# A change to a kernel

A Trainium2 kernel in Tile for eight cores. Each change is traced through the code before it is run; then its result is given, and at the end why.

## The inputs

From the reference program:

~~~python
kernel_name = 'mk_decoder_preln_d1_seqx_r2_029c3d'
~~~

The reference program's inputs, by name, type and shape, before any split over the cores:

~~~text
x: bfloat16 [4, 1024, 512]
ctx_1024: bfloat16 [4, 1024, 512]
L0_attn_Wqkv: bfloat16 [512, 1536]
L0_attn_bqkv: bfloat16 [1536]
L0_attn_Wout: bfloat16 [512, 512]
L0_attn_bout: bfloat16 [512]
L0_xattn_wq: bfloat16 [512, 512]
L0_xattn_bq: bfloat16 [512]
L0_xattn_wk: bfloat16 [512, 512]
L0_xattn_bk: bfloat16 [512]
L0_xattn_wv: bfloat16 [512, 512]
L0_xattn_bv: bfloat16 [512]
L0_xattn_wo: bfloat16 [512, 512]
L0_xattn_bo: bfloat16 [512]
L0_xattn_pos_bias: bfloat16 [1024, 1024]
L0_xattn_gamma: bfloat16 [512]
L0_xattn_beta: bfloat16 [512]
L0_xattn_w1: bfloat16 [512, 2048]
L0_xattn_b1: bfloat16 [2048]
L0_xattn_w2: bfloat16 [2048, 512]
L0_xattn_b2: bfloat16 [512]
L0_ffn_w1: bfloat16 [2048, 512]
L0_ffn_conv_w: bfloat16 [2048, 1, 3]
L0_ffn_conv_b: bfloat16 [2048]
L0_ffn_w2: bfloat16 [512, 2048]
~~~

## The kernel

This version passes the check below. Parts that the changes do not touch are left out, as marked.

~~~python
import math
import numpy as np
import concourse.tile as tile
from concourse import mybir, bass
from concourse.masks import make_identity
from concourse.libnrt import PhysicalAddress, get_dma_mask_from_physical, logical_to_physical_core_id
AF = mybir.ActivationFunctionType
ALU = mybir.AluOpType
AX = mybir.AxisListType
BF = mybir.dt.bfloat16
F16 = mybir.dt.float16
F32 = mybir.dt.float32
E = mybir.EngineType
G8 = [list(range(8))]
NH = 16
HALF = 512
EPS = 1e-5
B8 = ("core_a", "core_b", "hbm")
def input_shard_spec():
    return {
        "x": (("core_a", "core_b"), "hbm", None),
        "ctx_1024": (("core_a", "core_b"), "hbm", None),
        "L0_xattn_pos_bias": ("hbm", None),
        "L0_ffn_w1": (B8, None),
        "L0_ffn_w2": (None, B8),
    }
def _slopes():
    start = 2 ** (-2 ** (-(math.log2(NH) - 3)))
    return np.asarray([start**i for i in range(NH)], np.float32)
def _alibi_table():
    d = np.abs(np.arange(1024) - 511).astype(np.float32)
    return np.exp(-_slopes()[:, None] * d[None, :])
# ... lines 33 to 50 left out
class _Banks:
    AT = {"sc": 0, "acc0": 8192, "acc1": 10240, "mm": 12288, "ops0": 0, "ops1": 2048, "ops2": 4096, "ops3": 6144}
    AT.update({"b%d" % i: 2048 * i for i in range(8)})
    def __init__(self, pool):
        self.pool = pool
    def tile(self, shape, dt, name, tag=None, bufs=1):
        tag = tag or name
        return self.pool.tile(list(shape), dt, name=name, tag=tag, bufs=bufs, offset=self.AT[tag])
def weave(chains, skew):
    n = max(len(c) for c in chains) + skew * (len(chains) - 1)
    for t in range(n):
        for a, c in enumerate(chains):
            i = t - skew * a
            if 0 <= i < len(c) and c[i] is not None:
                c[i]()
def kernel(tc, ins, outs):
    with tc.manual_schedule(engines={E.PE, E.Activation, E.DVE, E.Pool}):
        _body(tc, ins, outs)
def _body(tc, ins, outs):
    import ml_dtypes
    from contextlib import ExitStack
    nc = tc.nc
    pe, dve, act, pool, sp = nc.tensor, nc.vector, nc.scalar, nc.gpsimd, nc.sync
    alib_d = nc.inline_tensor(_alibi_table().astype(ml_dtypes.bfloat16), name="alibi_tab")
    core_d = nc.inline_tensor(_core_table(), name="core_tab")
    hf_sp = sp.partition_id() % 2
    def mm(out, lhsT, rhs, start, stop, **kw):
        pe.matmul(out, lhsT=lhsT, rhs=rhs, start=start, stop=stop, skip_group_check=True, **kw)
    def p2p(cc, out, in_, sem, arm, rank):
        lg = arm.logical
        ph = logical_to_physical_core_id(lg - lg % 8 + rank, arm.node_id_4)
        tgt = PhysicalAddress.from_phys(ph, node_id=arm.node_id_4)
        cc.remote_dma(out, in_, remote_sem=sem, pid=tgt.pnc, routing_id=tgt.rid,
                      dma_engine_mask=get_dma_mask_from_physical(int(arm) % 128, ph))
    with ExitStack() as top:
        cp = top.enter_context(tc.sbuf_pool(name="const", bufs=1))
        rp0 = top.enter_context(tc.sbuf_pool(name="rp0", bufs=1, side="right"))
        midst = ExitStack()
        mp = midst.enter_context(tc.sbuf_pool(name="mid", bufs=1, side="right"))
        st_s = ExitStack()
        stp = st_s.enter_context(tc.sbuf_pool(name="start", bufs=1, side="right"))
        pa = ExitStack()
        ap_ = pa.enter_context(tc.sbuf_pool(name="attn", bufs=1))
        psA = _Banks(top.enter_context(tc.psum_pool(name="psA", bufs=1)))
        ident = cp.tile([128, 128], BF, name="ident")
        make_identity(nc, ident[:])
        nhalf = cp.tile([128, 1], F32, name="nhalf")
        pool.memset(nhalf[:], -0.5)
        warm = cp.tile([128, 512], BF, name="warm")
        dve.memset(warm[:].bitcast(F32), 0.0)
        wps = psA.tile([128, 2, 512], F32, name="wps", tag="sc", bufs=2)
        for i in range(14):
            mm(wps[:, 0, :], warm[:, 0:128], warm[:], True, True)
        x_t = mp.tile([128, 4, 512], BF, name="x_t")
        xv = ins["x"][0].rearrange("(g p) d -> p g d", p=128)
        for g in range(4):
            sp.dma_start(out=x_t[:, g, :], in_=xv[:, g, :])
        wqkv = stp.tile([128, 4, 1536], BF, name="wqkv")
# ... lines 109 to 111 left out
        vrow = cp.tile([60, 128], BF, name="vrow")
# ... lines 113 to 116 left out
        crow = cp.tile([16, 128, 3], BF, name="crow")
        act.dma_start(out=crow[:], in_=ins["L0_ffn_conv_w"].rearrange("(j p) o t -> j p (o t)", p=128))
        w1n = mp.tile([128, 2, 512], BF, name="w1n")
        sp.dma_start(out=w1n[:], in_=ins["L0_ffn_w1"].rearrange("(a p) d -> p a d", p=128))
        w2n = mp.tile([128, 4, 256], BF, name="w2n")
        sp.dma_start(out=w2n[:], in_=ins["L0_ffn_w2"].rearrange("(a p) d -> p a d", p=128))
        al = []
        def load_al(hp):
            t = ap_.tile([128, 2, 896], BF, name="al", bufs=4)
            src = bass.AP(alib_d[:].tensor, 1024 * 2 * hp, [[1, 128], [1024, 2], [1, 896]])
            sp.dma_start(out=t[:], in_=src)
            al.append(t)
        for hp in range(2):
            load_al(hp)
        ctab = cp.tile([128, 178], F32, name="ctab")
# ... lines 132 to 134 left out
        wout = mp.tile([128, 4, 512], BF, name="wout")
        sp.dma_start(out=wout[:], in_=ins["L0_attn_Wout"].rearrange("(c p) n -> p c n", p=128))
        pw = mp.tile([128, 4, 3, 128], BF, name="pw")
# ... lines 138 to 145 left out
        for nm in ("wk", "wq", "wv"):
            xw[nm] = mp.tile([128, 4, 512], BF, name="x_" + nm)
            sp.dma_start(out=xw[nm][:], in_=ins["L0_xattn_" + nm].rearrange("(c p) n -> p c n", p=128))
        ctxt = mp.tile([128, 4, 512], BF, name="ctxt")
        sp.dma_start(out=ctxt[:], in_=ins["ctx_1024"][0].rearrange("(g p) d -> p g d", p=128))
        rows = cp.tile([128, 2, 512], BF, name="rows")
        pool.memset(rows[:], 0.0)
        for k, nm in enumerate(("L0_xattn_b2", "L0_xattn_bv")):
            sp.dma_start(out=rows[0:1, k, :], in_=ins[nm].rearrange("(o n) -> o n", o=1))
        bo_b = cp.tile([128, 2, 512], BF, name="bo_b")
        for k in range(2):
            sp.dma_start(out=bo_b[:, k, :], in_=ins[("L0_attn_bout", "L0_xattn_bo")[k]].rearrange("(o n) -> o n", o=1).broadcast_to([128, 512]))
        gb_b = cp.tile([128, 2, 512], BF, name="gb_b")
        for k, nm in enumerate(("gamma", "beta")):
            sp.dma_start(out=gb_b[:, k, :], in_=ins["L0_xattn_" + nm].rearrange("(o n) -> o n", o=1).broadcast_to([128, 512]))
        ones_row = cp.tile([128, 128], BF, name="ones_row")
        dve.memset(ones_row[:], 1.0)
        onesf = cp.tile([128, 128], F32, name="onesf")
        dve.memset(onesf[:], 1.0)
        vpo = ap_.tile([128, 4, NH, 33], BF, name="vpo")
        dve.memset(vpo[:, :, :, 32:33], 1.0)
        vpr = ap_.tile([128, 4, NH, 33], BF, name="vpr")
        vps = ap_.tile([128, 4, NH, 33], BF, name="vps")
        ident32 = cp.tile([128, 128], F32, name="ident32")
        pool.tensor_copy(ident32[:], ident[:])
        mk = mp.tile([128, 3, 128], BF, name="mk")
        pool.memset(mk[:], 1.0)
        pool.affine_select(out=mk[:, 0, :], in_=mk[:, 0, :], pattern=[[1, 128]], compare_op=ALU.is_gt, fill=0.0, base=0, channel_multiplier=-1)
        pool.affine_select(out=mk[:, 2, :], in_=mk[:, 2, :], pattern=[[-1, 128]], compare_op=ALU.is_gt, fill=0.0, base=0, channel_multiplier=1)
        def ln_small(src, tag, nb=True):
            d = {}
            def s1():
                d["st"] = cp.tile([128, 6], F32, name="st", bufs=4)
                dve.bn_stats(d["st"][:], src())
            def s2():
                d["mv"] = cp.tile([128, 2], F32, name="mv", bufs=4)
                dve.bn_aggr(d["mv"][:], d["st"][:])
            def s3():
                d["ve"] = cp.tile([128, 1], F32, name="ve", bufs=4)
                dve.tensor_scalar(d["ve"][:], d["mv"][:, 1:2], EPS, None, ALU.add)
                d["rs"] = cp.tile([128, 1], F32, name="rs", bufs=4)
                pool.tensor_tensor(d["rs"][:], d["ve"][:], nhalf[:], ALU.pow)
            def s4():
                if nb:
                    d["nb"] = cp.tile([128, 1], F32, name="nb", bufs=4)
                    dve.scalar_tensor_tensor(d["nb"][:], d["mv"][:, 0:1], -1.0, d["rs"][:], ALU.mult, ALU.mult)
            return d, [s1, s2, s3, s4]
        xnT = stp.tile([128, 4, 512], BF, name="xnT")
        kTo = ap_.tile([128, 4, 512], BF, name="kTo")
        kTr = ap_.tile([128, 4, 512], BF, name="kTr")
        qT = ap_.tile([128, 4, 512], BF, name="qT")
        def ln1_chain(g):
            d, ch = ln_small(lambda: x_t[:, g, :], "a", nb=False)
            def norm():
                d["xn"] = stp.tile([128, 512], BF, name="xn", bufs=2)
                dve.tensor_scalar(d["xn"][:], x_t[:, g, :], d["mv"][:, 0:1], d["rs"][:], ALU.subtract, ALU.mult)
            def tp():
                pt = d["pt"] = psA.tile([128, 4, 128], BF, name="pt", tag="mm", bufs=2)
                for c in range(4):
                    pe.transpose(pt[:, c, :], d["xn"][:, 128 * c:128 * c + 128], ident[:])
            def ev():
                act.copy(xnT[:, :, 128 * g:128 * g + 128], d["pt"][:])
            return ch[:3] + [None, norm, tp, ev]
        weave([ln1_chain(g) for g in range(4)], 2)
        vcol = cp.tile([128, 60], F32, name="vcol")
        pt = psA.tile([128, 60], BF, name="ptv", tag="mm", bufs=2)
# ... lines 212 to 215 left out
        def proj(kind, j):
            d = {}
            def a(c0):
                def f():
                    if c0 == 0:
                        d["ps"] = psA.tile([128, 512], F32, name="ps", tag="mm", bufs=2)
                    for c in (c0, c0 + 1):
                        if kind == "v":
                            mm(d["ps"][:], xnT[:, c, 128 * j:128 * j + 128], wqkv[:, c, 1024:1536], c == 0, c == 3)
                        else:
                            o = 512 if kind == "k" else 0
                            mm(d["ps"][:], wqkv[:, c, o + 128 * j:o + 128 * j + 128], xnT[:, c, :], c == 0, c == 3)
                return f
            def e():
                if kind == "v":
                    dve.tensor_copy(vpo[:, j, :, 0:32], d["ps"][:].rearrange("p (h d) -> p h d", h=NH))
                else:
                    o, dst = (4, kTo) if kind == "k" else (0, qT)
                    if kind == "q" and j == 0:
                        act.activation(dst[:, j, :], d["ps"][:], AF.Identity, bias=bqk[:, o + j:o + j + 1])
                    else:
                        dve.tensor_scalar(dst[:, j, :], d["ps"][:], bqk[:, o + j:o + j + 1], None, ALU.add)
            return [a(0), a(2), e]
        for f in proj("k", 0) + proj("q", 0):
            f()
        wsum = cp.tile([128, 2], F32, name="wsum")
        junk = stp.tile([128, 1024], BF, name="junk")
        act.activation(junk[:], w1n[:].rearrange("p a b -> p (a b)"), AF.Abs, accum_out=wsum[:, 0:1])
        act.activation(junk[:], w2n[:].rearrange("p a b -> p (a b)"), AF.Abs, accum_out=wsum[:, 1:2])
        wsg = cp.tile([128, 8, 2], F32, name="wsg")
# ... lines 246 to 249 left out
        sched = defaultdict(list)
        def at(step, *fs):
            sched[step] += fs
        def onpe(f):
            f.pe = True
            return f
        for g in range(4):
            at(g, *proj("v", g))
        for i, (kd, j) in enumerate((("k", 1), ("q", 1), ("k", 2), ("k", 3), ("q", 2), ("q", 3))):
            fs = proj(kd, j)
            st0 = (4, 6, 8, 10, 12, 24)[i]
            at(st0, onpe(fs[0]))
            at(st0 + 1, onpe(fs[1]), fs[2])
        def xch(part):
            def f():
                js = slice(2 * part, 2 * part + 2)
                outs_ = [kTr[:, js, :]] + ([vpr[:]] if part == 0 else [])
                with tc.collective(replica_groups=G8, shared_outs=outs_, sems=2, stream="kv%d" % part) as cc:
                    for arm in tc.SwitchCoreId([E.Pool]):
                        r = arm.logical % 8
                        p2p(cc, kTr[:, js, :], kTo[:, js, :], cc.sems[0], arm, r ^ 1)
                        if part == 0:
                            p2p(cc, vpr[:], vpo[:], cc.sems[1], arm, r ^ 1)
                    cc.wait_inc(cc.sems[0], 16, acquire=[kTr[:, js, :]])
                    if part == 0:
                        cc.wait_inc(cc.sems[1], 16, acquire=[vpr[:]])
            return f
        at(6, xch(0), lambda: [vsc(g) for g in range(4)])
        at(12, xch(1))
        wmean = cp.tile([128, 2], F32, name="wmean")
        winv = cp.tile([128, 2], F32, name="winv")
        w1s = mp.tile([128, 4, 256], BF, name="w1s")
        w2s = mp.tile([128, 2, 512], F16, name="w2s")
        w1q = rp0.tile([128, 4, 8, 256], BF, name="w1q")
        w2q = cp.tile([128, 8, 2, 512], F16, name="w2q")
        noff = cp.tile([128, 128], F16, name="noff")
        pool.memset(noff[:], -1536.0)
        corr = cp.tile([128, 512], F32, name="corr")
        def corrf(i):
            def f():
                ps = bank()
                for k in range(8):
                    mm(ps[:], noff[:], w2q[:, 4 * i + k // 2, k % 2, :], k == 0, k == 7)
                wd["c", i] = ps
            return f
        def corre(i):
            if i == 0:
                dve.tensor_copy(corr[:], wd["c", i][:])
            else:
                dve.tensor_tensor(corr[:], corr[:], wd["c", i][:], ALU.add)
        wst = cp.tile([128, 2], F32, name="wst")
        wd = {}
        def wq0():
            dve.tensor_reduce(wst[:], wsg[:].rearrange("p r f -> p f r"), AX.X, ALU.add)
        def wq1():
            psw = psA.tile([128, 2], F32, name="psw", tag="mm", bufs=2)
            mm(psw[:], onesf[:], wst[:], True, True)
            dve.tensor_scalar(wmean[:], psw[:], 1.0 / (2048 * 512), 1e-5, ALU.mult, ALU.max)
            dve.reciprocal(winv[:], wmean[:])
        def wq2(k, part):
            def f():
                src = (w1n, w2n)[k][:].rearrange("p a b -> p (a b)")
                if part == 0:
                    wd[k] = mp.tile([128, 1024], F16, name="qt1", bufs=1)
                    dve.tensor_scalar(wd[k][:], src, winv[:, k:k + 1], 1536.0, ALU.mult, ALU.add)
                else:
                    dve.tensor_scalar(src, wd[k][:], 1536.0, -1.0, ALU.subtract, ALU.max)
                    dve.tensor_scalar(src, src, 1.0, None, ALU.min)
            return f
        def wtr(k):
            d = {}
            def a(i):
                def f():
                    if i == 0:
                        d["pt"] = psA.tile([128, 8, 128], BF, name="ptw", tag="mm", bufs=2)
                    for n in range(4 * i, 4 * i + 4):
                        src = w1n[:, n % 2, 128 * (n // 2):128 * (n // 2) + 128] if k == 0 else w2n[:, n % 4, 128 * (n // 4):128 * (n // 4) + 128]
                        pe.transpose(d["pt"][:, n, :], src, ident[:])
                return f
            def e():
                dst = w1s if k == 0 else w2s
                dve.tensor_copy(dst[:].rearrange("p a b -> p (a b)"), d["pt"][:].rearrange("p a b -> p (a b)"))
            return [a(0), a(1), e]
        def wbc():
            with tc.collective(replica_groups=G8, shared_outs=[w1q[:], w2q[:]], sems=1, stream="s1") as cc:
                i1 = cc.remote_dma_broadcast_einops(w1q[:], w1s[:], remote_sem=cc.sems[0], repeat="R p a f -> S p a R f")
                i2 = cc.remote_dma_broadcast_einops(w2q[:], w2s[:], remote_sem=cc.sems[0], repeat="R p a f -> S p R a f")
                cc.wait_inc(cc.sems[0], i1 + i2, acquire=[w1q[:], w2q[:]])
        gk = ctab[:, 98:162].rearrange("p (a h) -> p a h", a=4)
        fq = ctab[:, 34:98].rearrange("p (a h) -> p a h", a=4)
        def vsc(g):
            pool.tensor_tensor(vps[:, g, :, :], vpr[:, g, :, :], gk[:, g, :].unsqueeze(2).broadcast_to([128, NH, 33]), ALU.mult)
        ewT = cp.tile([128, 6, 3, 128], BF, name="ewT")
        cf8 = cp.tile([128, 512], BF, name="cf8")
        pool.memset(cf8[:], 0.0)
        wmx = cp.tile([128, 4], F32, name="wmx")
        cc_t = cp.tile([128, 4], F32, name="cc_t")
        c8 = cp.tile([128, 4, 8], BF, name="c8")
        def ew1():
            for a in range(4):
                pool.tensor_tensor(pw[:, a, :, :], pw[:, a, :, :], mk[:], ALU.mult)
            pool.tensor_scalar(pw[:, 0, 0, :], pw[:, 0, 0, :], ctab[:, 0:1], None, ALU.mult)
            pool.tensor_scalar(pw[:, 3, 2, :], pw[:, 3, 2, :], ctab[:, 1:2], None, ALU.mult)
        def ew2_(a):
            def f():
                dve.tensor_reduce(wmx[:, a:a + 1], pw[:, a, :, :].rearrange("p n j -> p (n j)"), AX.X, ALU.max)
            return f
        def ew2b():
            dve.tensor_scalar(wmx[:], wmx[:], 0.0, -1.0, ALU.max, ALU.mult)
            act.activation(cc_t[:], wmx[:], AF.Exp)
        ew2 = [ew2_(0), ew2_(1), ew2_(2), ew2_(3), ew2b]
        def ew3(a):
            def f():
                act.activation(pw[:, a, :, :], pw[:, a, :, :], AF.Exp, bias=wmx[:, a:a + 1])
                if a == 0:
                    pool.tensor_scalar(pw[:, 0, 0, :], pw[:, 0, 0, :], ctab[:, 0:1], None, ALU.mult)
                if a == 3:
                    pool.tensor_scalar(pw[:, 3, 2, :], pw[:, 3, 2, :], ctab[:, 1:2], None, ALU.mult)
            return f
        def ew4(a):
            d = {}
            def f():
                d["pt"] = psA.tile([128, 3, 128], BF, name="pt3", tag="mm", bufs=2)
                for n in range(3):
                    pe.transpose(d["pt"][:, n, :], pw[:, a, n, :], ident[:])
            def e():
                v = ewT[:, a, 2, :]
                dst = bass.AP(v.tensor, v.offset, [v.ap[0], [256, 3], [1, 128]])
                dve.tensor_copy(dst, d["pt"][:])
            return [f, e]
        def ew5a():
            dve.tensor_tensor(c8[:], ctab[:, 2:34].rearrange("p (a b) -> p a b", a=4), cc_t[:].unsqueeze(2).broadcast_to([128, 4, 8]), ALU.mult)
        def ew5b():
            pt = psA.tile([8, 4, 128], BF, name="pt4", tag="mm", bufs=2)
            for a in range(4):
                pe.transpose(pt[:, a, :], c8[:, a, :], ident[:])
            dve.tensor_copy(cf8[0:8, :], pt[:].rearrange("p a t -> p (a t)"))
        ew5 = [ew5a, ew5b]
        convwf = cp.tile([128, 3, 16], F32, name="convwf")
        dcv = cp.tile([128, 16, 3, 128], BF, name="dcv")
        def dcvf(i):
            def f():
                dve.tensor_scalar(dcv[:, i // 3, i % 3, :], ident[:], convwf[:, i % 3, i // 3:i // 3 + 1], None, ALU.mult)
            return f
        def misc2():
            pt = psA.tile([128, 3, 16], BF, name="ptc", tag="mm", bufs=2)
            for t in range(3):
                pe.transpose(pt[:, t, :], crow[:, :, t], ident[0:16, 0:16])
            dve.tensor_copy(convwf[:], pt[:])
        def al_rev(hp, g):
            v = al[hp][:, :, 128 * g:128 * g + 512]
            (p0, p1), (h0, h1), _ = v.ap
            return bass.AP(v.tensor, v.offset + 511, [[p0, p1], [h0, h1], [-1, 512]])
        ao = mp.tile([128, 4, 512], BF, name="ao")
        aoT = mp.tile([128, 4, 512], BF, name="aoT")
        isq = 1.0 / math.sqrt(32.0)
        at(0, ew1)
        at(13, wq0)
        at(14, wq1)
        for i, (k, p_) in enumerate(((0, 0), (0, 1), (1, 0), (1, 1))):
            at((16, 17, 18, 24)[i], wq2(k, p_))
        for k in range(2):
            fs = wtr(k)
            for i in range(3):
                at((21, 22, 24, 28, 29, 32)[3 * k + i], onpe(fs[i]) if i < 2 else fs[i])
        at(33, wbc)
        for i in range(5):
            at((25, 26, 32, 33, 34)[i], ew2[i])
        for a in range(4):
            at(36 + 2 * a, ew3(a))
            fs = ew4(a)
            at(41 + 2 * a, onpe(fs[0]))
            at(42 + 2 * a, fs[1])
        at(43, ew5[0])
        at(46, ew5[1])
        at(12, misc2)
        units = [(0, 0), (1, 0), (2, 0), (3, 0), (0, 1), (4, 0), (1, 1), (5, 0), (2, 1), (6, 0), (3, 1), (7, 0), (4, 1), (5, 1), (6, 1), (7, 1)]
        steps = [(hp, sd, g) for hp, sd in units for g in range(4)]
        accs, oss, pms = {}, {}, {}
        def aot(c):
            d = {}
            def f():
                d["pt"] = psA.tile([128, 4, 128], BF, name="pta", tag="mm", bufs=2)
                for a in range(4):
                    pe.transpose(d["pt"][:, a, :], ao[:, a, 128 * c:128 * c + 128], ident[:])
            def e():
                dve.tensor_scalar(aoT[:, c, :], d["pt"][:].rearrange("p a t -> p (a t)"), vcol[:, 8 + c:9 + c], None, ALU.add)
            return [f, e]
        def pv(i):
            hp, sd, g = steps[i]
            if g == 0:
                accs[hp, sd] = psA.tile([128, 4, 2, 33], F32, name="acc%d" % sd, bufs=1)
            acc, v = accs[hp, sd], (vpo, vps)[sd]
            for a in range(4):
                for r in range(2):
                    mm(acc[:, a, r, :], pms[i][:, r, 128 * a:128 * a + 128], v[:, g, 2 * hp + r, :], g == 0 and a == 0 and r == 0, g == 3)
            if g == 3:
                if sd == 0:
                    oss[hp] = ap_.tile([128, 4, 2, 33], F32, name="oS", bufs=5)
                    dve.tensor_copy(oss[hp][:], acc[:])
                else:
                    os_ = oss[hp]
                    tmp = ap_.tile([128, 4, 2, 33], F32, name="tmp", bufs=2)
                    dve.tensor_tensor(tmp[:], acc[:], fq[:, :, 2 * hp:2 * hp + 2].unsqueeze(3).broadcast_to([128, 4, 2, 33]), ALU.mult)
                    dve.tensor_tensor(os_[:], os_[:], tmp[:], ALU.add)
                    rc = ap_.tile([128, 4, 2], F32, name="rc", bufs=2)
                    dve.reciprocal(rc[:], os_[:, :, :, 32])
                    dve.tensor_tensor(ao[:, :, 64 * hp:64 * hp + 64].rearrange("p a (r d) -> p a r d", r=2), os_[:, :, :, 0:32],
                                      rc[:].unsqueeze(3).broadcast_to([128, 4, 2, 32]), ALU.mult)
                    if hp % 2 == 1:
                        fs = aot(hp // 2)
                        st0 = min(i + 7, 62) if hp < 7 else 99
                        at(st0, fs[0])
                        at(st0 + 1, fs[1])
        bones = ap_.tile([128, 4], BF, name="bones")
        sqs, sqf = {}, {}
        gm_ = ap_.tile([4, 3, 4], F32, name="gm_")
        vi = cp.tile([1, 1], mybir.dt.int32, name="vi")
        gd = {}
        def g_b():
            with nc.allow_low_precision("one term"):
                dve.tensor_reduce(bones[:], ident[:].rearrange("p (b j) -> p b j", b=4), AX.X, ALU.add)
        def g_sq(k, c):
            def f():
                src = (qT, kTo, kTr)[k]
                sqs[k, c] = ap_.tile([128, 512], BF, name="sqs", bufs=2)
                t = sqs[k, c]
                pool.tensor_tensor(t[:], src[:, c, :], src[:, c, :], ALU.mult)
            return f
        def g_fd(k, c):
            def f():
                t = sqs[k, c]
                dve.tensor_tensor(t[:, 0:256], t[:, 0:256], t[:, 256:512], ALU.max)
                sqf[k, c] = ap_.tile([128, 128], BF, name="sqf", bufs=4)
                dve.tensor_tensor(sqf[k, c][:], t[:, 0:128], t[:, 128:256], ALU.max)
            return f
        def g_mm(k, c):
            def f():
                ps = psA.tile([4, 128], F32, name="psg", tag="mm", bufs=2)
                mm(ps[:], bones[:], sqf[k, c][:], True, True)
                dve.tensor_reduce(gm_[:, k, c:c + 1], ps[:], AX.X, ALU.max)
            return f
        def g_v():
            a = ap_.tile([4, 4], F32, name="ga")
            dve.tensor_tensor(a[:], gm_[:, 1, :], gm_[:, 2, :], ALU.max)
            dve.tensor_tensor(a[:], a[:], gm_[:, 0, :], ALU.mult)
            b = ap_.tile([4, 4], F32, name="gb")
            dve.tensor_scalar(b[:], a[:], 40.0 * 40.0 * 32.0, -1.0, ALU.is_le, ALU.mult)
            gd["s"] = ap_.tile([4, 1], F32, name="gs")
            dve.tensor_reduce(gd["s"][:], b[:], AX.X, ALU.add)
        def g_w():
            ps = psA.tile([1, 1], F32, name="psv", tag="mm", bufs=2)
            mm(ps[:], onesf[0:4, 0:1], gd["s"][:], True, True)
            dve.tensor_scalar(vi[:], ps[:], 16.0, None, ALU.add)
        at(20, g_b)
        for a in range(4):
            at(27 + 2 * a, lambda a=a: pool.tensor_tensor(x_t[:, a, :], x_t[:, a, :], bo_b[:, 0, :], ALU.add))
        gs = (48, 49, 50, 51, 52, 53, 54, 55, 56, 57, 58, 59)
        for n in range(12):
            at(gs[n] - 6, g_sq(n // 4, n % 4))
            at(gs[n] - 3, g_fd(n // 4, n % 4))
            at(gs[n], onpe(g_mm(n // 4, n % 4)))
        at(61, g_v)
        at(62, g_w)
        def exact_attention():
            base = ap_.tile([128, 512], F16, name="xbase", tag="pm", bufs=4)
            pool.iota(base[:], pattern=[[-1, 512]], base=0, channel_multiplier=1, allow_small_or_imprecise_dtypes=True)
            sh = ap_.tile([128, 1], F32, name="xsh")
            dve.tensor_tensor(sh[:], ctab[:, 0:1], ctab[:, 1:2], ALU.subtract)
            dve.tensor_scalar(sh[:], sh[:], 512.0, None, ALU.mult)
            dist = ap_.tile([128, 2, 512], F16, name="xdist", tag="pm", bufs=4)
            with tc.For_i(0, 4, 1) as a:
                dve.tensor_copy(dist[:, 0, :], base[:])
                dve.tensor_scalar(dist[:, 1, :], base[:], sh[:], None, ALU.add)
                for sd in range(2):
                    dve.scalar_tensor_tensor(dist[:, sd, :], dist[:, sd, :], -1.0, dist[:, sd, :], ALU.mult, ALU.max)
                dve.tensor_scalar(base[:], base[:], 128.0, None, ALU.add)
                with tc.For_i(0, 4, 1) as j:
                    qj = ap_.tile([128, 128], BF, name="xqj", tag="sqf", bufs=4)
                    dve.tensor_copy(qj[:].rearrange("p (o t) -> p o t", o=1), qT[:, bass.ds(j, 1), bass.ds(a * 128, 128)])
                    kj = ap_.tile([128, 2, 512], BF, name="xkj", tag="pm", bufs=4)
                    vj = ap_.tile([128, 2, 4, 4, 33], BF, name="xvj", tag="al", bufs=4)
                    for sd in range(2):
                        dve.tensor_copy(kj[:, sd:sd + 1, :], (kTo, kTr)[sd][:, bass.ds(j, 1), :])
                        dve.tensor_copy(vj[:, sd, :, :, :], (vpo, vpr)[sd][:, :, bass.ds(j * 4, 4), :])
                    slj = ap_.tile([128, 4], F32, name="xsl", bufs=2)
                    dve.tensor_copy(slj[:], ctab[:, bass.ds(j * 4 + 162, 4)])
                    aoj = ap_.tile([128, 128], BF, name="xaoj", tag="sqf", bufs=4)
                    for h in range(4):
                        rr = 32 * h
                        sc = [psA.tile([128, 512], F32, name="xsc", tag="mm", bufs=2) for _ in range(2)]
                        th = [ap_.tile([128, 512], F32, name="xt", tag="pr", bufs=5) for _ in range(2)]
                        m_ = ap_.tile([128, 3], F32, name="xm", bufs=2)
                        for sd in range(2):
                            mm(sc[sd][:], qj[rr:rr + 32, :], kj[rr:rr + 32, sd, :], True, True, tile_position=(rr, 0))
                        for sd in range(2):
                            dve.scalar_tensor_tensor(th[sd][:], dist[:, sd, :], slj[:, h:h + 1], sc[sd][:], ALU.mult, ALU.add)
                            dve.tensor_reduce(m_[:, sd:sd + 1], th[sd][:], AX.X, ALU.max)
                        dve.tensor_tensor(m_[:, 2:3], m_[:, 0:1], m_[:, 1:2], ALU.max)
                        dve.tensor_scalar(m_[:, 2:3], m_[:, 2:3], -isq, None, ALU.mult)
                        p_ = ap_.tile([128, 8, 128], BF, name="xp", tag="pr", bufs=5)
                        for sd in range(2):
                            act.activation(p_[:, 4 * sd:4 * sd + 4, :].rearrange("p n k -> p (n k)"), th[sd][:], AF.Exp, bias=m_[:, 2:3], scale=isq)
                        pt = psA.tile([128, 8, 128], BF, name="xpt", tag="acc0", bufs=1)
                        for n in range(8):
                            pe.transpose(pt[:, n, :], p_[:, n, :], ident[:])
                        pT = ap_.tile([128, 8, 128], BF, name="xpT", tag="pr", bufs=5)
                        dve.tensor_copy(pT[:], pt[:])
                        acc = psA.tile([128, 33], F32, name="xacc", tag="acc1", bufs=1)
                        for n in range(8):
                            mm(acc[:], pT[:, n, :], vj[:, n // 4, n % 4, h, :], n == 0, n == 7)
                        rc = ap_.tile([128, 1], F32, name="xrc", bufs=2)
                        dve.reciprocal(rc[:], acc[:, 32:33])
                        dve.tensor_scalar(aoj[:, rr:rr + 32], acc[:, 0:32], rc[:], None, ALU.mult)
                    dve.tensor_copy(ao[:, bass.ds(a, 1), bass.ds(j * 128, 128)], aoj[:].rearrange("p (o d) -> p o d", o=1))
            for c in range(3):
                for f in aot(c):
                    f()
        LAG = 3
        for i, (hp, sd, g) in enumerate(steps):
            j, r0 = hp // 2, 2 * (hp % 2)
            kk = (kTo, kTr)[sd]
            sc = psA.tile([128, 2, 512], F32, name="sc", bufs=2)
            for r in range(2):
                rr = 32 * (r0 + r)
                mm(sc[:, r, :], kk[rr:rr + 32, j, 128 * g:128 * g + 128], qT[rr:rr + 32, j, :], True, True, tile_position=(rr, 0))
            pr = ap_.tile([128, 2, 512], BF, name="pr", bufs=5)
            act.activation(pr[:], sc[:], AF.Exp, scale=isq)
            for f in sched.pop(i, ()):
                f()
            if sd == 0:
                pm = ap_.tile([128, 2, 512], BF, name="pm", bufs=4)
                dve.tensor_tensor(pm[:], pr[:], al_rev(hp, g), ALU.mult)
                pms[i] = pm
                if g == 3 and hp + 4 < 8:
                    load_al(hp + 4)
            else:
                pms[i] = pr
            if i == 10:
                st_s.close()
            if i >= LAG:
                pv(i - LAG)
        ops = {}
        def mpre(i):
            for k in (2 * i, 2 * i + 1):
                ps = ops[k] = psA.tile([128, 512], F32, name="ops%d" % k)
                mm(ps[:], ident[:], x_t[:, k, :], True, False)
        for i in range(len(steps) - LAG, len(steps)):
            pv(i)
            if i >= len(steps) - 2:
                mpre(i - len(steps) + 2)
        viol = nc.values_load(vi[0:1, 0:1], min_val=0, max_val=16)
        with tc.If(viol > 0, preferred_fallthrough_block=True):
            exact_attention()
        sched.clear()
        pa.close()
        late = top.enter_context(tc.sbuf_pool(name="late", bufs=1, reuse_waits="tile"))
        bk, bq = [4], [4, 5, 6, 7, 4, 5, 7, 4, 6, 0, 1, 2, 3, 0, 1, 2, 3, 0, 1, 5, 7, 4, 6, 2, 5, 7, 4, 6, 3, 2, 0, 1, 3]
        def bank(shape=(128, 512), dt=F32):
            i = bq.pop(0) if bq else bk[0] % 8
            bk[0] = i + 1
            return psA.tile(list(shape), dt, name="mmb", tag="b%d" % i)
        wst_ = ExitStack()
        wp = wst_.enter_context(tc.sbuf_pool(name="wp", bufs=1, reuse_waits="tile"))
        af_s = ExitStack()
        bp = af_s.enter_context(tc.sbuf_pool(name="aft", bufs=1, reuse_waits="tile"))
        x1 = late.tile([128, 4, 512], F32, name="x1")
        x2 = late.tile([128, 4, 512], F32, name="x2")
        xqT = late.tile([128, 4, 512], BF, name="xqT")
        wo = wp.tile([128, 4, 512], BF, name="wo")
        sp.dma_start(out=wo[:], in_=ins["L0_xattn_wo"].rearrange("(c p) n -> p c n", p=128))
        w1 = wp.tile([128, 4, 2048], BF, name="w1")
        sp.dma_start(out=w1[:], in_=ins["L0_xattn_w1"].rearrange("(c p) n -> p c n", p=128))
        emN = wp.tile([128, 4, 512], BF, name="emN")
        embT = mp.tile([128, 4, 512], BF, name="embT")
        def op_chain(a):
            ts = slice(128 * a, 128 * a + 128)
            d = {}
            d["ps"] = ops[a]
            e, ch = ln_small(lambda: d["ps"][:], "b")
            def m0():
                for c in range(4):
                    mm(d["ps"][:], aoT[:, c, ts], wout[:, c, :], False, c == 3)
            def cpx():
                act.copy(x1[:, a, :], d["ps"][:])
            def norm():
                e["xn"] = bp.tile([128, 512], BF, name="xnb", bufs=2)
                act.activation(e["xn"][:], d["ps"][:], AF.Identity, bias=e["nb"][:], scale=e["rs"][:])
            def em():
                dve.tensor_tensor(emN[:, a, :], e["xn"][:], ctxt[:, a, :], ALU.add)
            def tp():
                e["pt"] = bank((128, 4, 128), BF)
                for c in range(4):
                    pe.transpose(e["pt"][:, c, :], emN[:, a, 128 * c:128 * c + 128], ident[:])
            def ev():
                (dve.tensor_copy if a % 2 else act.copy)(embT[:, :, ts], e["pt"][:])
            return [m0, ch[0], ch[1], ch[2], ch[3], norm] + [em], [tp, ev, cpx]
        opc = [op_chain(a) for a in range(4)]
# ... lines 648 to 653 left out
        def kmm(h):
            def f():
                hs_ = slice(256 * h, 256 * h + 256)
                for m in range(4):
                    if h == 0:
                        kps.append(bank())
                    for c in range(4):
                        mm(kps[m][:, hs_], xw["wk"][:, c, 128 * m:128 * m + 128], embT[:, c, hs_], h == 0 and c == 0, c == 3)
                    if h == 1:
                        dve.tensor_reduce(kmx[:, m:m + 1], kps[m][:], AX.X, ALU.max)
            return f
        kmx = cp.tile([128, 4], F32, name="kmx")
        sg = bp.tile([128, 4, 512], BF, name="sg")
        bqh = cp.tile([128, 4], F32, name="bqh")
        dve.tensor_scalar(bqh[:], bqx, 0.5, None, ALU.mult)
        qps = []
        def qmm(h):
            hs_ = slice(256 * h, 256 * h + 256)
            for m in range(4):
                if h == 0:
                    qps.append(bank())
                for c in range(4):
                    mm(qps[m][:, hs_], xw["wq"][:, c, 128 * m:128 * m + 128], embT[:, c, hs_], h == 0 and c == 0, c == 3)
                if h == 1:
                    act.activation(sg[:, m, :], qps[m][:], AF.Tanh, bias=bqh[:, m:m + 1], scale=0.5)
                    dve.tensor_scalar(sg[:, m, :], sg[:, m, :], 0.5, 0.5, ALU.mult, ALU.add)
        weave([opc[a][0] + [None] * (3 if a > 1 else 0) + opc[a][1] for a in range(4)] + [[None, corrf(0)] + [None] * 3 + [lambda: corre(0)], [None] * 6 + [kmm(0)]], 1)
        qmm(0)
        kmr = cp.tile([128, 4], F32, name="kmr")
# ... lines 683 to 687 left out
        oneh = bp.tile([128, 4, 4], BF, name="oneh")
# ... lines 689 to 691 left out
        xe = bp.tile([128, 4, 2, 512], BF, name="xe")
        xh = bp.tile([128, 2, 2, 512], BF, name="xh")
        pool.memset(xh[:], 0.0)
        s8 = bp.tile([128, 2, 512], BF, name="s8")
        pool.memset(s8[:], 0.0)
        BO = (0, 3, 1, 2)
        qmm(1)
        pvs = {}
        for b in BO:
            ps = pvs[b] = bank()
            for c in range(4):
                mm(ps[:], embT[:, c, 128 * b:128 * b + 128], xw["wv"][:, c, :], c == 0, False)
            mm(ps[:], ones_row[:], rows[:, 1, :], False, True)
        km = cp.tile([128, 4], F32, name="km")
        dve.tensor_tensor(km[:], kmx[:], kmr[:], ALU.max)
        dve.tensor_scalar(km[:], km[:], -1.0, None, ALU.mult)
        ekT = bp.tile([128, 4, 512], BF, name="ekT")
# ... lines 709 to 728 left out
        for k in (1, 0):
            spb = bank((4, 512))
            for i, b in enumerate(BO):
                mm(spb[:], oneh[:, b, :], xe[:, b, k, :], i == 0, i == 3)
            act.copy(s8[0:4, k, :], spb[:])
# ... lines 734 to 739 left out
            for m in range(4):
                ps = nd[m, k] = bank()
                ms = slice(128 * m, 128 * m + 128)
                for b in range(4):
                    lo, hi = max(0, b - 1), min(3, b + 1)
                    mm(ps[:, 128 * lo:128 * hi + 128], xe[:, b, k, ms], ewT[:, b + 1, lo - b + 1:hi - b + 2, :].rearrange("p n t -> p (n t)"), b == 0, False)
        for a in range(4):
            pool.tensor_tensor(emN[:, a, :], emN[:, a, :], bo_b[:, 1, :], ALU.add)
        for a in range(4):
            pool.tensor_tensor(x1[:, a, :], x1[:, a, :], gb_b[:, 1, :], ALU.add)
        yT = bp.tile([128, 4, 512], BF, name="yT")
        rds, tns, rdb = {}, {}, {}
        def yTf(m):
            dve.tensor_tensor(yT[:, m, :], tns[m][:], rdb[m], ALU.mult)
        for k in (1, 0):
            for m in range(4):
                ps = nd[m, k]
                ms = slice(128 * m, 128 * m + 128)
                mm(ps[:, 0:128], xh[:, 0, k, ms], ewT[:, 0, 2, :], False, False)
                mm(ps[:, 384:512], xh[:, 1, k, ms], ewT[:, 5, 0, :], False, False)
                mm(ps[:], s8[:, k, ms], cf8[:], False, True)
                if k == 1:
                    rds[m] = bp.tile([128, 512], F32, name="rd%d" % m)
# ... lines 763 to 767 left out
                else:
                    tns[m] = bp.tile([128, 512], BF, name="tn%d" % m)
# ... lines 770 to 774 left out
        aT = wp.tile([128, 4, 512], BF, name="aT")
        def half_t(src, pt, a):
            for c in range(4):
                pe.transpose(pt[c // 2][:, c % 2, 128 * (a % 2):128 * (a % 2) + 128], src[:, 128 * c:128 * c + 128], ident[:])
        hp_ = {}
        def wo_chain(a):
            ts = slice(128 * a, 128 * a + 128)
            d = {}
            e, ch = ln_small(lambda: d["ps"][:], "c")
            def m0():
                ps = d["ps"] = bank()
                for c in range(4):
                    mm(ps[:], yT[:, c, ts], wo[:, c, :], c == 0, False)
                mm(ps[:], ident[:], emN[:, a, :], False, True)
            def norm():
                e["zn"] = wp.tile([128, 512], BF, name="zn", bufs=4)
                act.activation(e["zn"][:], d["ps"][:], AF.Identity, bias=e["nb"][:], scale=e["rs"][:])
            def tp():
                if a % 2 == 0:
                    hp_[a // 2] = [bank((128, 2, 256), BF) for _ in range(2)]
                half_t(e["zn"], hp_[a // 2], a)
            def ev():
                if a % 2 == 1:
                    pt = hp_[a // 2]
                    for c in range(4):
                        dst = aT[:, c, 256 * (a // 2):256 * (a // 2) + 256]
                        if c < 2:
                            dve.tensor_scalar(dst, pt[0][:, c, :], gam_c[:, c:c + 1], bet_c[:, c:c + 1], ALU.mult, ALU.add)
                        else:
                            act.activation(dst, pt[1][:, c - 2, :], AF.Identity, bias=bet_c[:, c:c + 1], scale=gam_c[:, c:c + 1])
# ... lines 805 to 808 left out
        weave([woc[0][0] + [None] * 5 + woc[0][1], woc[1][0] + [None] * 2 + woc[1][1], woc[2][0], woc[3][0]], 4)
        af_s.close()
        midst.close()
        ff_s = ExitStack()
        fp1 = ff_s.enter_context(tc.sbuf_pool(name="ff1", bufs=1, reuse_waits="tile"))
        w2 = fp1.tile([128, 16, 512], BF, name="w2")
        sp.dma_start(out=w2[:], in_=ins["L0_xattn_w2"].rearrange("(c p) n -> p c n", p=128))
        h1T = fp1.tile([128, 16, 512], BF, name="h1T")
        for h in range(2):
            hs_ = slice(256 * h, 256 * h + 256)
            for m2 in range(8):
                if h == 0 and m2 in (4, 5):
# ... lines 821 to 833 left out
        def sm1(nm, n=1):
            return cp.tile([128, n], F32, name=nm, bufs=4)
        def f1_chain(a):
# ... lines 837 to 840 left out
            def m0():
                ps = d["ps"] = bank()
                mm(ps[:], ones_row[:], rows[:, 0, :], True, False)
                for c in range(4):
                    mm(ps[:, 128 * c:128 * c + 128], aT[:, c, ts], ident[:], False, False)
                for c in range(13):
                    mm(ps[:], h1T[:, c, ts], w2[:, c, :], False, False)
            def m1():
                for c in range(13, 16):
                    mm(d["ps"][:], h1T[:, c, ts], w2[:, c, :], False, c == 15)
            def gm():
                d["t1"] = fp1.tile([128, 512], BF, name="t1d", bufs=2)
                dve.scalar_tensor_tensor(d["t1"][:], d["ps"][:], e["mv"][:, 0:1], gb_b[:, 0, :], ALU.subtract, ALU.mult)
            def ad():
                dve.scalar_tensor_tensor(x2[:, a, :], d["t1"][:], e["rs"][:], x1[:, a, :], ALU.mult, ALU.add)
            def nm():
                d["nm"] = sm1("smn")
                dve.tensor_scalar(d["nm"][:], e2["mv"][:, 0:1], -1.0, None, ALU.mult)
            def ab():
                d["ab"] = fp1.tile([128, 512], F32, name="abx", bufs=2)
                act.activation(d["ab"][:], x2[:, a, :], AF.Abs, bias=d["nm"][:])
            def amx():
                d["am"] = sm1("am")
                dve.tensor_reduce(d["am"][:], d["ab"][:], AX.X, ALU.max)
            def sc1_():
                d["t"] = sm1("ivt")
                dve.tensor_scalar(d["t"][:], d["am"][:], e2["rs"][:], 1e-5, ALU.mult, ALU.max)
            def sc2_():
                d["r"] = sm1("ivr")
                dve.reciprocal(d["r"][:], d["t"][:])
                d["iv"] = sm1("iv")
                pool.tensor_scalar(d["iv"][:], d["t"][:], 1.0 / 127.0, None, ALU.mult)
                d["ivb"] = sm1("ivb")
                pool.tensor_scalar(d["ivb"][:], d["iv"][:], -1536.0, None, ALU.mult)
            def sc3_():
                d["s"] = sm1("sq")
                dve.scalar_tensor_tensor(d["s"][:], d["r"][:], 127.0, e2["rs"][:], ALU.mult, ALU.mult)
            def sc4_():
                d["b"] = sm1("sb")
                dve.tensor_scalar(d["b"][:], d["nm"][:], d["s"][:], 1536.0, ALU.mult, ALU.add)
            def q1():
                d["q16"] = fp1.tile([128, 512], F16, name="q16", bufs=3)
                act.activation(d["q16"][:], x2[:, a, :], AF.Identity, bias=d["b"][:], scale=d["s"][:])
            def q2():
                d["xq"] = fp1.tile([128, 512], BF, name="xq", bufs=4)
                act.activation(d["xq"][:], d["q16"][:], AF.Identity, bias=d["ivb"][:], scale=d["iv"][:])
            def tp():
                if a % 2 == 0:
                    hpq[a // 2] = [bank((128, 2, 256), BF) for _ in range(2)]
                half_t(d["xq"], hpq[a // 2], a)
            def ev():
                if a % 2 == 1:
                    for i, f in ((0, act.copy), (1, dve.tensor_copy)):
                        f(xqT[:, 2 * i:2 * i + 2, 256 * (a // 2):256 * (a // 2) + 256], hpq[a // 2][i][:])
# ... lines 895 to 897 left out
        SK = 8
        def w1q_l(c, m):
            return w1q[:, c, m // 2, 128 * (m % 2):128 * (m % 2) + 128]
        fq_s = ExitStack()
        fp0 = fq_s.enter_context(tc.sbuf_pool(name="ffnh", bufs=1, reuse_waits="tile", side="right"))
        hs = fp0.tile([128, 16, 514], BF, name="hs")
        def hmm(h, m0, m1, eng=None):
# ... lines 905 to 926 left out
        halr = fp0.tile([128, 2, 4], BF, name="halr")
        dve.memset(halr[:], 0.0)
        edge = fp0.tile([128, 2, 4], BF, name="edge")
# ... lines 930 to 939 left out
        hal = fp0.tile([128, 4, 2], BF, name="hal")
        def halo():
            dve.tensor_copy(hal[:], halr[:].rearrange("p s c -> p c s"))
            psh = bank((128, 16, 2))
            for m in range(16):
                for c in range(4):
                    mm(psh[:, m, :], w1q_l(c, m), hal[:, c, :], m == 0 and c == 0, c == 3)
            dve.tensor_scalar(hs[:, :, 0], psh[:, :, 0], wmean[:, 0:1], None, ALU.mult)
            dve.tensor_scalar(hs[:, :, 513], psh[:, :, 1], wmean[:, 0:1], None, ALU.mult)
# ... lines 949 to 952 left out
        wst_.close()
        fp = top.enter_context(tc.sbuf_pool(name="ffn", bufs=1, reuse_waits="tile"))
        outf = outs[0].rearrange("b s d -> (b s) d").rearrange("(r a p) d -> p r a d", r=8, p=128)
        slT = fp.tile([128, 16, 512], BF, name="slT")
        D = {}
        def conv(h):
# ... lines 959 to 961 left out
            def mmf(m2):
                def f():
                    ps = bank((128, 2, 256))
                    for k in range(2):
                        m = 2 * m2 + k
                        for t in range(3):
                            mm(ps[:, k, :], dcv[:, m, t, :], hs[:, m, 256 * h + t:256 * h + t + 256], k == 0 and t == 0, t == 2)
                    for k in range(2):
                        m = 2 * m2 + k
                        act.activation(slT[:, m, hs_], ps[:, k, :], AF.Silu, bias=convb_c[:, m:m + 1])
                return f
            def red(i):
                def f():
                    mx = fp.tile([128, 256], BF, name="mx", bufs=3)
                    dve.tensor_reduce(mx[:], slT[:, 4 * i:4 * i + 4, hs_].rearrange("p m t -> p t m"), AX.X, ALU.max, apply_absolute_value=True)
                    if i:
                        mn = fp.tile([128, 256], BF, name="mn", bufs=2)
                        dve.tensor_tensor(mn[:], d["mx"][:], mx[:], ALU.max)
                        mx = mn
                    d["mx"] = mx
                return f
# ... lines 983 to 987 left out
        def scale1(h):
# ... lines 989 to 998 left out
            dg = d["dg"] = fp.tile([128, 2, 128], F32, name="dg", bufs=2)
# ... lines 1000 to 1003 left out
        def scale2(h):
            d = D[h]
            pb_ = bank((128, 256))
            mm(pb_[:], onesf[:], d["dg"][:].rearrange("p n t -> p (n t)"), True, True)
            sB = d["sB"] = fp.tile([128, 256], F32, name="sB", bufs=2)
            dve.tensor_copy(sB[:], pb_[:])
            d["q"] = fp.tile([128, 16, 256], F16, name="qT", bufs=2)
        def qmul(h, m2):
            d = D[h]
            t = d["t", m2] = fp.tile([128, 2, 256], F32, name="qp" if m2 > 3 else "qt", bufs=4)
            (pool if m2 > 3 else dve).tensor_tensor(t[:], slT[:, 2 * m2:2 * m2 + 2, 256 * h:256 * h + 256], d["sB"][:].unsqueeze(1).broadcast_to([128, 2, 256]), ALU.mult)
        def qadd(h, m2):
            d = D[h]
            act.activation(d["q"][:, 2 * m2:2 * m2 + 2, :], d["t", m2][:], AF.Copy, bias=1536.0)
        def zz(h, n):
            a = 2 * h + n
            dve.scalar_tensor_tensor(x2[:, a, :], corr[:], D[h]["osc"][:, n:n + 1], x2[:, a, :], ALU.mult, ALU.add)
        def out_mm(h, n, m0=0, m1=16, cs=slice(0, 512)):
            d = D[h]
            if m0 == 0:
                d["o", n, cs.start] = bank((128, cs.stop - cs.start))
            for m in range(m0, m1):
                mm(d["o", n, cs.start][:], d["q"][:, m, 128 * n:128 * n + 128], w2q[:, m // 2, m % 2, cs], m == 0, m == 15)
        def out_(h, n, cs=slice(0, 512)):
# ... lines 1028 to 1030 left out
            ot = fp.tile([128, cs.stop - cs.start], BF, name="ot%d" % (cs.stop - cs.start), bufs=3)
# ... lines 1032 to 1047 left out
        og = fp.tile([128, 4, 8, 512], BF, name="og")
# ... lines 1049 to 1095 left out
~~~

## The check

Each version is built for the chip and then run in the instruction-level simulator with its race detector on. The run must end, and the outputs must be finite and agree with the reference within bounds. A version can fail by a data race, a semaphore race, a deadlock, NaN or inf, wrong values, a read of memory that it has not written, or a refusal by the build. The simulator fills memory that was never written with NaN and refuses most reads of bytes that still belong to an earlier tile. Tile gives a tile its slot at its first write; tiles of one tag take their slots in the order in which the code first writes them, while other ready work may be reordered; a deadlock over slots is found when the kernel is built.

## Change 1, to the kernel above

~~~diff
--- before.py
+++ after.py
@@ -88,6 +88,7 @@
         midst = ExitStack()
         mp = midst.enter_context(tc.sbuf_pool(name="mid", bufs=1, side="right"))
         st_s = ExitStack()
+        qz_s = ExitStack()
         stp = st_s.enter_context(tc.sbuf_pool(name="start", bufs=1, side="right"))
         pa = ExitStack()
         ap_ = pa.enter_context(tc.sbuf_pool(name="attn", bufs=1))
@@ -96,6 +97,9 @@
         make_identity(nc, ident[:])
         nhalf = cp.tile([128, 1], F32, name="nhalf")
         pool.memset(nhalf[:], -0.5)
+        qz = [ap_.tile([128, 4, 512], BF, name="qz%d" % j) for j in range(2)]
+        for j in range(2):
+            pool.memset(qz[j][:].rearrange("p r t -> p (r t)").bitcast(F32), 0.0)
         warm = cp.tile([128, 512], BF, name="warm")
         dve.memset(warm[:].bitcast(F32), 0.0)
         wps = psA.tile([128, 2, 512], F32, name="wps", tag="sc", bufs=2)
@@ -253,13 +257,23 @@
         def onpe(f):
             f.pe = True
             return f
-        for g in range(4):
-            at(g, *proj("v", g))
-        for i, (kd, j) in enumerate((("k", 1), ("q", 1), ("k", 2), ("k", 3), ("q", 2), ("q", 3))):
+        def qzf(j, r):
+            def f():
+                rr = slice(32 * r, 32 * r + 32)
+                dve.tensor_copy(qz[j][rr, r, :], qT[rr, j, :])
+            return f
+        for r in range(4):
+            at(1 + r // 2, qzf(0, r))
+        for i, (kd, j, st0) in enumerate((("v", 0, 0), ("v", 1, 1), ("v", 2, 2), ("k", 1, 3), ("v", 3, 4), ("q", 1, 5), ("k", 2, 7), ("k", 3, 9), ("q", 2, 12), ("q", 3, 14))):
             fs = proj(kd, j)
-            st0 = (4, 6, 8, 10, 12, 24)[i]
-            at(st0, onpe(fs[0]))
-            at(st0 + 1, onpe(fs[1]), fs[2])
+            if i < 6:
+                at(st0, *fs)
+            else:
+                at(st0, fs[0])
+                at(st0 + 1, fs[1], fs[2])
+            if kd == "q":
+                for r in range(4):
+                    at((0, 5, 17, 28)[j] + r // 2, qzf(j, r))
         def xch(part):
             def f():
                 js = slice(2 * part, 2 * part + 2)
@@ -572,6 +586,9 @@
             sc = psA.tile([128, 2, 512], F32, name="sc", bufs=2)
             for r in range(2):
                 rr = 32 * (r0 + r)
+                if i > 3:
+                    mm(sc[:, r, :], kk[:, j, 128 * g:128 * g + 128], qz[j][:, r0 + r, :], True, True)
+                    continue
                 mm(sc[:, r, :], kk[rr:rr + 32, j, 128 * g:128 * g + 128], qT[rr:rr + 32, j, :], True, True, tile_position=(rr, 0))
             pr = ap_.tile([128, 2, 512], BF, name="pr", bufs=5)
             act.activation(pr[:], sc[:], AF.Exp, scale=isq)
@@ -585,8 +602,11 @@
                     load_al(hp + 4)
             else:
                 pms[i] = pr
-            if i == 10:
+            if i == 16:
                 st_s.close()
+                qzp = qz_s.enter_context(tc.sbuf_pool(name="qzp", bufs=1, side="right"))
+                qz += [qzp.tile([128, 4, 512], BF, name="qz2"), qz[0]]
+                dve.memset(qz[2][:].rearrange("p r t -> p (r t)"), 0.0)
             if i >= LAG:
                 pv(i - LAG)
         ops = {}
@@ -602,6 +622,7 @@
         with tc.If(viol > 0, preferred_fallthrough_block=True):
             exact_attention()
         sched.clear()
+        qz_s.close()
         pa.close()
         late = top.enter_context(tc.sbuf_pool(name="late", bufs=1, reuse_waits="tile"))
         bk, bq = [4], [4, 5, 6, 7, 4, 5, 7, 4, 6, 0, 1, 2, 3, 0, 1, 2, 3, 0, 1, 5, 7, 4, 6, 2, 5, 7, 4, 6, 3, 2, 0, 1, 3]
@@ -621,7 +642,7 @@
         w1 = wp.tile([128, 4, 2048], BF, name="w1")
         sp.dma_start(out=w1[:], in_=ins["L0_xattn_w1"].rearrange("(c p) n -> p c n", p=128))
         emN = wp.tile([128, 4, 512], BF, name="emN")
-        embT = mp.tile([128, 4, 512], BF, name="embT")
+        embT = bp.tile([128, 4, 512], BF, name="embT")
         def op_chain(a):
             ts = slice(128 * a, 128 * a + 128)
             d = {}
~~~

### Trace

1. Hunks in order.
   - `qz_s = ExitStack()` adds a stack.
   - `qz0` and `qz1`, [128,4,512] BF, are added to `attn` (4096 B each) and memset on Pool.
   - The projection schedule is rewritten, and `qzf` copies are added on DVE.
   - For `i > 3` the score matmul contracts over 128 partitions with `qz[j]`.
   - `st_s.close()` moves from 10 to 16. A right-side pool `qzp` follows, holding `qz2`, and `qz[3]` becomes an alias of `qz[0]`.
   - `qz_s.close()` comes before `pa.close()`.
   - `embT` moves from `mid` to `aft`.

2. Does the full contraction give the same score? `qzf(j, r)` writes `qz[j][rr, r, :]` from `qT[rr, j, :]` with rr = 32r..32r+31. Column block r is then zero outside its quadrant. For hp=1, r0=2 and r=0 the read is `qz[0][:, 2, :]`, live on partitions 64..95, which matches the old rr=64. The other 96 rows multiply finite `kk` values by zero. Each output of 512 fp32 is one bank, with start and stop both True. The values agree.

3. Who writes all of `kk` and `qz` before the first wide read?
   - `kTo[:, j, :]` is written on all 128 partitions by `proj("k", j)`. `kTr` is filled over all partitions by `xch`.
   - The Pool memset covers 4*512 BF, or 1024 F32 words per partition, so every byte of `qz0` and `qz1` is set. `qz2` is covered by the DVE memset over 2048 elements.

4. When is each `qz` ready?
   - j=0: copies at steps 1 and 2, first wide read at step 4 (hp=1). `qT[:, 0]` is written before the loop.
   - j=1: q1 runs whole at step 5. `at(st0, *fs)` is registered before `qzf(1, 0)` at 5, and the rest are at 6. hp=2 starts at step 8.
   - j=2: q2 is at 12 and 13 and the copies at 17 and 18. hp=4 is unit 5, step 20. `qz[2]` enters the list at i=16, after that step's scheduled work and before step 17's.
   - j=3: q3 is at 14 and 15 and the copies at 28 and 29. hp=6 is unit 9, step 36.
   
   The list is extended in place, so the `qzf` closure sees the new entries.

5. Does the alias `qz[3] = qz[0]` destroy live queries? j=0 is read for hp 0 and 1. Their last unit is (1,1), unit 6, steps 24..27. The overwrite comes in program order at step 28. Tile orders the DVE write after the PE reads of the same tile. The zero rows are never overwritten, since block r gets the same quadrant again. Nor is there a cycle: PE's step 27 scores need an `sc` slot freed by the step 25 exp, and nothing that DVE issues from step 28 on.

6. Do keys and values still arrive in time?
   - v0, v1, v2, v3 run at steps 0, 1, 2, 4. `pv(0..3)` runs at 3, 4, 5, 6, after each step's scheduled work, so each g is written first.
   - k1 at 3 precedes hp=2 at 8 and `xch(0)` at 6, which sends `kTo[:, 0:2]` and all of `vpo`.
   - k2 at 7 and 8 and k3 at 9 and 10 precede `xch(1)` at 12. hp=4 needs k2 at 20.
   - The first remote read of `kTr` is step 16, after `acquire` in `xch(0)`.
   - Semaphore waits of 16 and their streams are untouched.

7. Can two `mm` slots jam?
   - Step 12 opens q2's `ps`, then `misc2` opens and drains `ptc`. q2 finishes at 13.
   - Step 14 opens q3, then `wq1` opens and drains `psw`. q3 finishes at 15.
   - Steps 7..10 hold one open projection.
   - `wtr(0)` opens at 21 and drains at 24, and the old q3 at 24 is gone. At most two are open, and each drain is issued before a third request.

8. Does the removed `onpe` tag matter? The printed loop calls `f()` only and never tests `.pe`. That closes it.

9. PE neighbours and banks: steps 0..3 still use row tiles, with r=0 and r=1 in separate banks. A later wide matmul into the same `sc` slot is separated by the exp that releases it. The Trainium skill's PSUM page warns of different row tiles writing one bank together. The two r outputs never share a bank, and slot reuse waits on the Activation read.

10. Does `qz2` land on live bytes? After `st_s.close()` it reuses the right-side bytes of `start`. The last users of `xnT` and `wqkv` are q3's matmuls at steps 14 and 15. The junk activations and ln1 are earlier. The `qz2` memset takes its slot after those releases, and PE reaches them without needing anything from that memset. Later `mid` requests in the loop are only `qt1`, whose tag first appears in step 16's scheduled work, before `qzp` opens. `ao` and `aoT` are older.

11. Space.
    - `attn` in padded bytes: al 14336, three v tiles 12672, k/q tiles 12288, oS 5280, tmp 2112, smalls about 480, sqs and sqf 3072, pr 10240, pm 8192, qz 8192. The sum is 76864.
    - With `start` (12288+4096+2048+2048 = 20480) that is 97344 above const, rp0 and mid.
    - The afterwards phase over the same bases: late 20480, wp 32768 (wo, w1, emN, aT, zn), aft printed tiles 45088 with `embT`. The sum is 98336.
    - That phase held the same total before the change, since `embT` counted in `mid` then and both pools are live together. It fitted, so 97344 fits. The margin is only 992 B plus hidden `aft` tiles, less hidden `start` ones.

12. Is `embT` in `aft` alive for all readers? Printed readers are `kmm`, `qmm` and the `pvs` loop, all before `af_s.close()`. `midst.close()` follows directly, so its lifetime is the same. `bp` exists before the tile is requested. Its bytes formerly belonged to attention tiles, and its first write waits on their release like `xnb`'s.

13. Pool order at the end: `qz_s` (right) closes before `mid` below it, and `pa` is on the left. `exact_attention` reads `qT`, `kTo`, `kTr`, `vpo` and `vpr`, never `qz`, so the conditional is unaffected. Operand rules also hold: the copies start at partitions 0/32/64/96 for source and destination alike, BF to BF in SBUF. Pool's memset targets SBUF.

14. Weighing: no fault follows from the printed lines. The riskiest new access is the overwrite of `qz[0]` at step 28. It is closed by `units`, which puts (1,1) at steps 24..27, and by tracked ordering. The tight SBUF sum is the remaining doubt. The forecast is that the version passes.

Verdict before the run: it passes the check (chance of passing: 86 in 100).

### Result

The version passed the check.

## Why change 1 passed

A near version deadlocked:

~~~text
concourse.bass_interp.DeadlockException: Deadlock detected!
Tile al_1595 (needed by I-1596, InstDMACopy from kernel.py::131) is waiting for a slot of tag 'al' (without tag= or offset=, a tile's tag is its name) of pool 'attn' (bufs=4); all of that tag's slots are held by al_1515, al_173, al_175, al_397.
Tile acc0_1597 (needed by I-1598, InstMatmult from kernel.py::78) is waiting for a slot of tag 'acc0' (without tag= or offset=, a tile's tag is its name) of pool 'psA' (bufs=1); all of that tag's slots are held by acc0_1517.
If the tiles on a line above must be live at the same time, raise bufs= for their tag or give some of them another tag.
[cut]
~~~

From that version to this one:

~~~diff
--- before.py
+++ after.py
@@ -265,5 +265,5 @@
         for r in range(4):
             at(1 + r // 2, qzf(0, r))
-        for i, (kd, j, st0) in enumerate((("v", 0, 0), ("v", 1, 1), ("v", 2, 2), ("k", 1, 3), ("v", 3, 4), ("q", 1, 5), ("k", 2, 7), ("k", 3, 9), ("q", 2, 12), ("q", 3, 26))):
+        for i, (kd, j, st0) in enumerate((("v", 0, 0), ("v", 1, 1), ("v", 2, 2), ("k", 1, 3), ("v", 3, 4), ("q", 1, 5), ("k", 2, 7), ("k", 3, 9), ("q", 2, 12), ("q", 3, 14))):
             fs = proj(kd, j)
             if i < 6:
@@ -274,5 +274,5 @@
             if kd == "q":
                 for r in range(4):
-                    at(st0 + (0 if j == 1 else 2) + r // 2, qzf(j, r))
+                    at((0, 5, 17, 28)[j] + r // 2, qzf(j, r))
         def xch(part):
             def f():
@@ -603,5 +603,5 @@
             else:
                 pms[i] = pr
-            if i == 10:
+            if i == 16:
                 st_s.close()
                 qzp = qz_s.enter_context(tc.sbuf_pool(name="qzp", bufs=1, side="right"))
~~~

It could most easily have broken where `qz2` takes over the bytes of `start`. Under `tc.manual_schedule` each listed engine keeps the order of the code, so `dve.memset(qz[2]...)` holds everything later on DVE until the last reader of `xnT` and `wqkv` is done. Here q3's matmuls stand at steps 14 and 15 and the close is at `if i == 16:`, so those reads come earlier on PE and need nothing from the memset.

In the near version the close and memset stood at step 10, with q2 at 12 and q3 at 26. The memset waited for those later PE reads, and PE could not reach them. The `dve.tensor_copy(oss[hp][:], acc[:])` of `pv(7)`, also in step 10, stood behind the memset and kept `acc0`. Step 11's `pv(8)` then asked for a new `acc0`, likely the printed acc0_1597. `load_al(6)`, just before it, is likely al_1595; its slots are freed by DVE multiplications behind the memset. The message shows the blocked slots, not the memset; that link comes from the code.

The starting kernel also closes at 10 with q3 at 24, but its loop opens no new pool over those bytes.

On a chip. No chip run of this version is shown, and a pass in the simulator leaves that open.

The trace in hindsight. The forecast was right. Step 10 decided it: it places q3 at 14 and 15, before the close at 16, and notes that PE needs nothing from the memset to get there. Step 4 fixes the other side, with `qz[2]` in the list before step 17 asks for it. Step 4 has one harmless slip: `qzf(1, 1)` also runs at step 5, since `r // 2` is 0 for it, and only `qzf(1, 2)` and `qzf(1, 3)` run at step 6; all four still precede step 8. The sums of step 11 recount to 76864, 97344, 98336 and a margin of 992. That step left hidden tiles open, and step 12 rested partly on left-out lines; the pass settles that this build finds room and that the check finds no fault in `embT`'s new place.

To carry over. When a pool opened inside a manually scheduled loop reuses bytes of a closed one, find the last user (read or write) of the closed pool's tiles, scheduled callbacks included. Check that it is issued before the first write to the new tile, or that its engine can reach it without anything queued behind that write.
